# A change to a kernel

A Trainium2 kernel in raw Bass. Each change is traced through the code before it is run; then its result is given, and at the end why.

## The inputs

The reference program's inputs, by name, type and shape:

~~~text
L0_attn_x: float32 [16, 256, 128]
L0_attn_ln1_w: float32 [128]
L0_attn_ln1_b: float32 [128]
L0_attn_Wqk: float32 [32, 128]
L0_attn_bqk: float32 [32]
L0_attn_Wv: float32 [256, 128]
L0_attn_bv: float32 [256]
L0_attn_Wg: float32 [256, 128]
L0_attn_bg: float32 [256]
L0_attn_Wo: float32 [128, 256]
L0_attn_bo: float32 [128]
L0_attn_ln2_w: float32 [128]
L0_attn_ln2_b: float32 [128]
L0_attn_gamma: float32 [4, 32]
L0_attn_beta: float32 [4, 32]
L0_attn_pos_emb: float32 [65]
L0_ffn_Wr: float32 [128, 8]
L0_ffn_br: float32 [8]
L0_ffn_W1: float32 [8, 128, 512]
L0_ffn_b1: float32 [8, 512]
L0_ffn_g1: float32 [8, 512]
L0_ffn_be1: float32 [8, 512]
L0_ffn_W2: float32 [8, 512, 128]
L0_ffn_b2: float32 [8, 128]
L0_ffn_g2: float32 [8, 128]
L0_ffn_be2: float32 [8, 128]
L1_attn_Wd_q_w: float32 [128, 64]
L1_attn_Wd_q_b: float32 [64]
L1_attn_Wu_q_w: float32 [64, 128]
L1_attn_Wu_q_b: float32 [128]
L1_attn_Wq_r_w: float32 [64, 128]
L1_attn_Wq_r_b: float32 [128]
L1_attn_Wk_r_w: float32 [128, 128]
L1_attn_Wk_r_b: float32 [128]
L1_attn_Wd_kv_w: float32 [128, 64]
L1_attn_Wd_kv_b: float32 [64]
L1_attn_Wu_k_w: float32 [64, 128]
L1_attn_Wu_k_b: float32 [128]
L1_attn_Wu_v_w: float32 [64, 128]
L1_attn_Wu_v_b: float32 [128]
L1_attn_Wo_w: float32 [128, 128]
L1_attn_Wo_b: float32 [128]
L1_ffn_gate_w: float32 [8, 128]
L1_ffn_experts_gate_up: float32 [8, 352, 128]
L1_ffn_experts_down: float32 [8, 128, 176]
L1_ffn_shared_gate_w: float32 [352, 128]
L1_ffn_shared_up_w: float32 [352, 128]
L1_ffn_shared_down_w: float32 [128, 352]
L1_ffn_shared_expert_gate_w: float32 [1, 128]
~~~

## The kernel

This version passes the check below. Parts that the changes do not touch are left out, as marked.

~~~python
from collections import namedtuple
from contextlib import ExitStack
import numpy as np
import concourse.bass as bass
from concourse import mybir
F32 = mybir.dt.float32
F32R = mybir.dt.float32r
U32 = mybir.dt.uint32
I32 = mybir.dt.int32
ALU = mybir.AluOpType
ACT = mybir.ActivationFunctionType
AX = mybir.AxisListType
P = 128
B, S, D = 16, 256, 128
NT = B * S // P
# ... lines 16 to 19 left out
F = 512
# ... lines 21 to 27 left out
        self.sem, self.base = sem, 0
    def at(self, n):
        return n + self.base
# ... lines 31 to 41 left out
class Space:
    def __init__(self, tensor, at=0):
        self.tensor, self.at = tensor, at
    def take(self, parts, *shape):
        n = int(np.prod(shape))
        ap = self.tensor[0:parts, self.at:self.at + n]
        self.at += n
        assert self.at <= self.tensor.shape[1]
        names = "abcd"[:len(shape)]
        if len(shape) > 1:
            ap = ap.rearrange(f"p ({' '.join(names)}) -> p {' '.join(names)}", **dict(zip(names, shape)))
        return ap
# ... lines 54 to 67 left out
    per = 6 if twice else 2
# ... lines 69 to 90 left out
        ins = dve.tensor_scalar(xn[:, j, 0:width], p.X[:, g * n + j, 0:width], p.ln_mv[:, j, 0:1],
                                r[:, j:j + 1], ALU.subtract, ALU.mult)
    ins.then_inc(p.ln_free.sem, 1)
def x_transpose(pe, p, g, xn, bank, n=TG):
    pe.wait_ge(p.ln_free.sem, p.ln_free.at(g + 1))
    for j in range(n):
        ins = pe.transpose(bank[:, j * P:(j + 1) * P], xn[:, j, :], p.ident)
# ... lines 98 to 112 left out
        ins = pe.matmul(out, p.xl[:, par, c], wh, start=False, stop=True)
    ins.then_inc(p.lg.sem, 1)
def router_exp(act, p, g):
    act.wait_ge(p.rt1.sem, p.rt1.at(10 * g + 6))
    act.activation(p.rt_e[:], p.rt_d[:], ACT.Exp).then_inc(p.rte.sem, 1)
# ... lines 118 to 151 left out
REGION = B * S + P
# ... lines 153 to 161 left out
        ins = pe.transpose(p.bk[6][:, j * P:(j + 1) * P], xn[:, par, j, :], p.ident)
# ... lines 163 to 165 left out
        ins = pe.matmul(p.bk[4][:, j * NL:j * NL + n_log], p.xT[:, j * P:(j + 1) * P], p.wr_f[:, 0:n_log],
                        start=True, stop=True)
# ... lines 168 to 172 left out
    pe.matmul(out, p.before, m, start=True, stop=False)
# ... lines 174 to 181 left out
def route_exp_act(act, p, g):
    act.wait_ge(p.route_top.sem, p.route_top.at(10 * g + 6))
    act.activation(p.rt_e[:], p.rt_d[:], ACT.Exp).then_inc(p.route_e.sem, 1)
def route_stats_dve(dve, p, g, par, first=False):
    if not first:
# ... lines 187 to 199 left out
def route_apply_dve(dve, p, g, par, xn, width, first=False):
    if not first:
# ... lines 202 to 204 left out
        ins = dve.tensor_scalar(xn[:, par, j, 0:width], p.X[:, g * TG + j, 0:width], p.route_mv[:, par, j, 0:1],
                                p.route_r[:, par, j:j + 1], ALU.subtract, ALU.mult)
# ... lines 207 to 336 left out
    for par in range(2):
# ... lines 338 to 350 left out
    for row in rows:
        sp.dma_start(p.xs[bass.ds(row, P), :], p.zeros[:]).then_inc(p.zeroed.sem, 16)
def tiles_load_sp(sp, p, k, par, first=False):
    rows = [sp.value_load(p.tile_row[0:1, bass.ds(k * TG + j, 1)], min_val=0, max_val=XS_ROWS - P) for j in range(TG)]
    if first:
# ... lines 356 to 360 left out
    for j, row in enumerate(rows):
# ... lines 362 to 391 left out
        ins = pe.transpose(p.bk[6][:, j * P:(j + 1) * P], p.slots[:, par, j, :], p.ident)
# ... lines 393 to 402 left out
def moe_t2(pe, p, k, j, first):
    pe.wait_ge(p.act_r.sem, p.act_r.at(4 * k + j + 1))
    if not first or j >= 2:
        pe.wait_ge(p.act_t.sem, p.act_t.at(4 * k + j - 1))
    for c in range(FC):
        ins = pe.transpose(p.bk[2 + j % 2][:, c * P:(c + 1) * P], p.r[:, j, c * P:(c + 1) * P], p.ident)
# ... lines 409 to 412 left out
        ins = pe.matmul(p.bk[4 + par][:, j * P:(j + 1) * P], p.rT[:, j % 2, c * P:(c + 1) * P],
                        p.w2c[:, bass.ds((e * FC + c) * D, D)], start=(c == 0), stop=(c == FC - 1))
    ins.then_inc(p.outl.sem, 1)
def moe_pe_unit(pe, p, k, par, first=False, ahead=True, last=False):
    word = unit_word(pe, p, k)
    for j in range(TG):
        moe_t2(pe, p, k, j, first and par == 0)
        if j == 0 and not (first and par == 0):
            moe_t3(pe, p, k - 1, expert_of(word, 0), 1 - par, TG - 1)
        if j == 1 and not first:
# ... lines 423 to 433 left out
def moe_experts_pe(pe, p):
# ... lines 435 to 440 left out
    for k in range(2):
        moe_pe_unit(pe, p, k, k, first=True)
# ... lines 443 to 453 left out
def moe_act_unit(act, p, k, par, ahead=True, last=False):
# ... lines 455 to 486 left out
def moe_b(dve, p, k, par, first=False):
# ... lines 488 to 490 left out
    if not first:
# ... lines 492 to 512 left out
def moe_dve_unit(dve, p, k, par, ahead=True):
# ... lines 514 to 518 left out
def moe_experts_dve(dve, p):
# ... lines 520 to 526 left out
    moe_b(dve, p, 0, 0, first=True)
# ... lines 528 to 530 left out
    moe_b(dve, p, 1, 1, first=True)
# ... lines 532 to 551 left out
def moe_u(eng, p, k, par, passed, done, first=False):
    word = unit_word(eng, p, k)
    eng.wait_ge(p.dve_c.sem, p.dve_c.at(NC * k + NC))
    if not first:
        eng.wait_ge(p.ystored[par].sem, p.ystored[par].at(8 * (k - par)))
    for n, table in enumerate((p.g2b, p.be2b)):
# ... lines 558 to 564 left out
def moe_pool_unit(pool, p, k, par, first=False):
    moe_r(pool, p, k, par)
    moe_u(pool, p, k - 2, par, p.pool_passed, p.pl_u, first)
    moe_g(pool, p, k - 1, 1 - par)
def moe_experts_pool(pool, p):
# ... lines 570 to 572 left out
    for k in range(2, 4):
        moe_pool_unit(pool, p, k, k % 2, first=True)
# ... lines 575 to 580 left out
def moe_pe_group(pe, p, g, par, weights, last=False):
# ... lines 582 to 611 left out
def moe_dve_group(dve, p, g, par, weights, first=False, ahead=2):
# ... lines 613 to 615 left out
    if ahead >= 1:
        route_apply_dve(dve, p, g + 1, 1 - par, p.xn, P - 1, first)
# ... lines 618 to 624 left out
def moe_dve(dve, p, weights, prepare):
# ... lines 626 to 633 left out
    moe_dve_group(dve, p, 0, 0, weights, first=True)
# ... lines 635 to 649 left out
def moe_pool_group(pool, p, g, par, ahead=True):
# ... lines 651 to 704 left out
        ins = pe.matmul(p.bk[0][:, 0:D], p.ones_f[:], p.w2c[:, bass.ds((e * FC + c) * D, D)],
                        start=(c == 0), stop=(c == FC - 1))
# ... lines 707 to 709 left out
        ins = pe.matmul(p.bk[2][:, 0:D], p.be1s[:, c * P:(c + 1) * P], p.sc[:, bass.ds((e * FC + c) * D, D)],
                        start=(c == 0), stop=(c == FC - 1))
# ... lines 712 to 725 left out
    for w_h, w_l, bank, done, freed in ((p.wgh, p.wgl, p.bk[c % 2], p.gt_rows, p.silu_d),
                                        (p.wuh, p.wul, p.bk[2 + c % 2], p.up_rows, p.hid_d)):
# ... lines 728 to 741 left out
        ins = pe.transpose(p.bk[6][:, j * P:(j + 1) * P], f32(p.gw[:, j, :]), p.ident)
# ... lines 743 to 747 left out
    bank = p.bk[4 if routed else 5]
# ... lines 749 to 753 left out
        ins = pe.matmul(bank[:, j * P:(j + 1) * P], p.hT[0:m, c % HRING, j * P:(j + 1) * P],
                        p.wd[0:m, c * D:(c + 1) * D], start=(c in (0, NRC) and j == 0),
                        stop=(c in (NRC - 1, NCH - 1)), skip_group_check=True)
# ... lines 757 to 800 left out
def router_shared_exp(act, p, g):
    act.activation(p.rt_g[:], p.rt_l[:, :, E], ACT.Exp, scale=-1.0).then_inc(p.rtg.sem, 1)
# ... lines 803 to 928 left out
NB2 = 2
NQ = 2 * QK
def ga_project_pe(pe, p, b):
    pe.wait_ge(p.ga_xc.sem, p.ga_xc.at(b + 1))
    pe.wait_ge(p.ga_qk.sem, p.ga_qk.at(b))
    pe.matmul(p.bk[0][:, S:2 * S], p.ga_w[:, 0:2 * NQ], p.ga_xa[:], start=True, stop=True).then_inc(p.ga_qkp.sem, 1)
# ... lines 935 to 949 left out
        ins = pe.transpose(p.bk[7][:, q * P:(q + 1) * P], p.ga_g[:, q // 2, (q % 2) * P:(q % 2 + 1) * P], p.ident)
# ... lines 951 to 959 left out
def ga_warm_pe(pe, p, n):
    for _ in range(n):
        pe.matmul(p.bk[5][:, 0:S], p.w1h[:, 0:P], p.w1h[:, 0:S], start=True, stop=True)
def ga_pe_element(pe, p, b, par, behind=True, last=False):
# ... lines 964 to 967 left out
    for t in range(NB2):
        c = slice(t * P, (t + 1) * P)
        ins = pe.matmul(p.bk[4][:, S + t * P:S + (t + 1) * P], rp[0:QK, 1, c], rp[0:QK, 0, c], start=True, stop=True)
# ... lines 971 to 975 left out
        ins = pe.transpose(p.bk[6][:, t * NQ:(t + 1) * NQ], rp[:, 1, t * P:(t + 1) * P], p.ident[0:NQ, 0:NQ])
# ... lines 977 to 989 left out
        ins = pe.matmul(p.bk[4][0:NQ, 0:H], p.ga_k[:, t * NQ:(t + 1) * NQ], vg[:, t, 0:H],
                        start=(t == 0), stop=(t == NB2 - 1))
# ... lines 992 to 1003 left out
        ins = pe.matmul(o, rp[QK:NQ, 0, c], p.ga_s[QK:NQ, :], start=False, stop=True)
# ... lines 1005 to 1018 left out
def ga_x_act(act, p, b):
    act.wait_ge(p.xt.sem, p.xt.at(b + 1))
    act.wait_ge(p.ga_vgp.sem, p.ga_vgp.at(NB2 * b))
    act.activation(p.ga_xa[:], p.bk[0][:, 0:S], ACT.Copy).then_inc(p.ga_xc.sem, 1)
def ga_silu_act(act, p, b, par):
    act.wait_ge(p.ga_qkp.sem, p.ga_qkp.at(b + 1))
    act.wait_ge(p.ga_hd.sem, p.ga_hd.at(b))
    act.activation(p.ga_q[:], p.bk[0][:, S:2 * S], ACT.Silu).then_inc(p.ga_qk.sem, 1)
# ... lines 1027 to 1034 left out
def ga_act_element(act, p, b, par, behind=True, last=False):
# ... lines 1036 to 1042 left out
    act.activation(p.ga_s, p.bk[4][0:NQ, 0:H], ACT.Copy, scale=1.0 / S).then_inc(p.ga_kv.sem, 1)
# ... lines 1044 to 1056 left out
def ga_heads_dve(dve, p, b):
    dve.wait_ge(p.ga_qk.sem, p.ga_qk.at(b + 1))
    dve.wait_ge(p.ga_sw.sem, p.ga_sw.at(b))
    dve.tensor_tensor(p.ga_h[:], p.ga_q[:].unsqueeze(1).to_broadcast([P, 2, S]), p.ga_rt[:], ALU.mult)\
# ... lines 1061 to 1065 left out
def ga_moments_dve(dve, p, b):
    dve.wait_ge(p.ga_wop.sem, p.ga_wop.at(b + 1))
    dve.wait_ge(p.ga_x.sem, p.ga_x.at(NB2 * b))
    dve.tensor_tensor(p.ga_yy, p.bk[7][:, 0:S].rearrange("p (t d) -> p t d", t=NB2),
# ... lines 1070 to 1089 left out
def ga_dve_element(dve, p, b, par, behind=2, last=False, more=True, group=None):
    dve.wait_ge(p.ga_scp.sem, p.ga_scp.at(b + 1))
    dve.scalar_tensor_tensor(out=p.ga_a1, in0=p.bk[4][:, S:2 * S].rearrange("p (t k) -> p t k", t=NB2),
# ... lines 1093 to 1104 left out
    if more:
# ... lines 1106 to 1112 left out
    if more:
# ... lines 1114 to 1116 left out
def ga_dve_pair(dve, p, i, first=False, last=False):
    ga_dve_element(dve, p, 2 * i, 0, behind=0 if first else 2, more=not last, group=None if last else i + 1)
    ga_dve_element(dve, p, 2 * i + 1, 1, behind=1 if first else 2, last=last, more=not last)
def ga_dve(dve, p):
    combine_dve(dve, p, 0, p.ga_taken)
    dve.wait_ge(p.comb.sem, p.comb.at(TOP * TG))
    ln_stats(dve, p, 0, NB2)
    ln_apply(dve, p, 0, p.xn[:, 0], P - 1, NB2, True)
    ln_stats(dve, p, 1, NB2)
    ga_heads_dve(dve, p, 0)
    ga_turned_dve(dve, p, 0, 0)
    ln_apply(dve, p, 1, p.xn[:, 0], P - 1, NB2, True)
    ga_dve_pair(dve, p, 0, first=True)
    with dve.Fori(1, B // 2 - 1) as i:
        ga_dve_pair(dve, p, i)
    ga_dve_pair(dve, p, B // 2 - 1, last=True)
    ga_residual_dve(dve, p, B - 2)
    ga_moments_dve(dve, p, B - 1)
    ga_residual_dve(dve, p, B - 1)
def ga_out_pool(pool, p, b):
    pool.wait_ge(p.ga_y.sem, p.ga_y.at(5 * b + 5))
    pool.tensor_tensor(p.ga_ve, p.ga_mv[:, :, 1], p.eps8[:, 0:NB2], ALU.add).then_inc(p.ga_rs.sem, 1)
    pool.wait_ge(p.ga_rs.sem, p.ga_rs.at(2 * b + 1))
    pool.tensor_tensor(p.ga_sc, p.ga_ve, p.neg_half[:, 0:NB2], ALU.pow).then_inc(p.ga_rs.sem, 1)
    x = p.X[:, bass.ds(b * NB2, NB2), :]
    pool.tensor_tensor(x, x, p.ga_b2[:].unsqueeze(1).to_broadcast([P, NB2, D]), ALU.add).then_inc(p.ga_px.sem, 1)
def ga_pool_pair(pool, p, i, first=False, ahead=True, more=True):
    if ahead:
        combine_rows_pool(pool, p, i + 2)
    for k in range(TOP):
        if more:
            ln_scale(pool, p, 2 * i + k + 2, NB2, True)
        if ahead:
            combine_pool(pool, p, i + 2, p.ga_taken, k)
        if not (first and k == 0):
            ga_out_pool(pool, p, 2 * i + k - 1)
def ga_pool(pool, p):
    combine_begin_pool(pool, p, p.ga_taken)
    ln_scale(pool, p, 0, NB2, True)
    ln_scale(pool, p, 1, NB2, True)
    combine_group_pool(pool, p, 1, p.ga_taken)
    ga_pool_pair(pool, p, 0, first=True)
    with pool.Fori(1, NG - 2) as i:
        ga_pool_pair(pool, p, i)
    ga_pool_pair(pool, p, NG - 2, ahead=False)
    ga_pool_pair(pool, p, NG - 1, ahead=False, more=False)
    ga_out_pool(pool, p, B - 1)
def ga_bias_pool(pool, p):
    pool.wait_ge(p.dma_ga.sem, p.dma_ga.at(p.nga))
    pool.tensor_tensor(p.ga_bias[:], p.ga_bias[:], p.ga_mask[:], ALU.add).then_inc(p.gab.sem, 1)
def ga_weights_pe(pe, p):
    pe.wait_ge(p.dma_ga.sem, p.dma_ga.at(p.nga))
    for n, c in enumerate((slice(0, 2 * NQ), slice(2 * NQ, NW))):
        out = p.bk[n][:, 0:c.stop - c.start]
        pe.matmul(out, p.ga_ln_b[:], p.ga_w[:, c], start=True, stop=False)
        ins = pe.matmul(out, p.e_last[:], p.ga_brow[:, c], start=False, stop=True)
    ins.then_inc(p.gaw.sem, 1)
    pe.wait_ge(p.gar.sem, p.gar.at(4))
    pe.matmul(p.bk[3][0:NQ, :], p.ga_fold[:], flat(p.ga_h[:]), start=True, stop=True).then_inc(p.gar.sem, 1)
    pe.wait_ge(p.gaw.sem, p.gaw.at(6))
    pe.wait_ge(p.gar.sem, p.gar.at(6))
def ga_weights_dve(dve, p):
    dve.wait_ge(p.dma_ga.sem, p.dma_ga.at(p.nga))
    dve.wait_ge(p.gaw.sem, p.gaw.at(1))
    dve.tensor_scalar(p.ga_w[:], p.ga_w[:], p.ga_ln_w[:, 0:1], None, ALU.mult).then_inc(p.gaw.sem, 1)
    dve.tensor_scalar(p.ga_last[:], p.ga_last[:], p.ga_ln_w[:, 1:2], None, ALU.mult).then_inc(p.gaw.sem, 1)
    dve.wait_ge(p.gaw.sem, p.gaw.at(3))
    dve.tensor_tensor(p.ga_w[:], p.ga_w[:], p.ga_last[:], ALU.subtract).then_inc(p.gaw.sem, 1)
    dve.wait_ge(p.gaw.sem, p.gaw.at(4))
    dve.tensor_tensor(p.ga_w[:, 0:2 * NQ], p.ga_w[:, 0:2 * NQ], p.bk[0][:, 0:2 * NQ], ALU.add).then_inc(p.gaw.sem, 1)
    dve.tensor_tensor(p.ga_w[:, 2 * NQ:], p.ga_w[:, 2 * NQ:], p.bk[1][:], ALU.add).then_inc(p.gaw.sem, 1)
    for n in range(2):
        dve.tensor_scalar(p.ga_h[:, n, :], p.ga_trig[:], p.ga_gb[:, 2 * n + 1:2 * n + 2], None, ALU.mult)\
           .then_inc(p.gar.sem, 1)
        dve.tensor_scalar(p.ga_rt[:, n, :], p.ga_trig[:], p.ga_gb[:, 2 * n:2 * n + 1], None, ALU.mult)\
           .then_inc(p.gar.sem, 1)
    dve.wait_ge(p.gar.sem, p.gar.at(5))
    dve.tensor_copy(flat(p.ga_rb[:]), p.bk[3][0:NQ, :]).then_inc(p.gar.sem, 1)
    dve.wait_ge(p.gar.sem, p.gar.at(6))
NH, HD = 16, 8
HR = 32
HQ = P // HR
NHQ = NH // HQ
NPROD = 3 * HD
LATENT = 64
ATT_SCALE = 1.0 / float(np.sqrt(NH + 2 * LATENT))
SEARCH_BANKS = (1, 2, 5)
HALF_BANKS = (6, 0)
OUT_BANKS = (5, 6)
LAG = 2
NS1 = 12
def at_x_pe(pe, p, b):
    pe.wait_ge(p.at_kr.sem, p.at_kr.at(b))
    x_transpose(pe, p, b, p.xn[:, 0], p.bk[0], NB2)
def at_latent_pe(pe, p, b):
    pe.wait_ge(p.at_xc.sem, p.at_xc.at(b + 1))
    pe.matmul(p.bk[0][:, S:2 * S], p.at_w[:, 0:P], p.at_xa, start=True, stop=True).then_inc(p.at_ctp.sem, 1)
def at_kr_pe(pe, p, b):
    pe.wait_ge(p.at_ct.sem, p.at_ct.at(b + 1))
    for t in range(NB2):
        c = slice(t * P, (t + 1) * P)
        ins = pe.matmul(p.bk[0][:, c], p.at_xa[:, c], p.at_w[:, P:2 * P], start=True, stop=True)
    ins.then_inc(p.at_krp.sem, 1)
def at_project_pe(pe, p, b):
    pe.wait_ge(p.at_mx.sem, p.at_mx.at(NH * b))
    for n in range(2):
        r = slice(n * LATENT, (n + 1) * LATENT)
        for t in range(NB2):
            ins = pe.matmul(p.bk[1 + n][:, 2 * t * D:2 * (t + 1) * D], p.at_c[r, t * P:(t + 1) * P], p.at_u[r, :],
                            start=True, stop=True)
        ins.then_inc(p.at_prp.sem, 1)
def at_turn_pe(pe, p, t, which, bank):
    for q in range(NHQ):
        src = p.at_sk[:, which, t, q * HQ:(q + 1) * HQ, :].rearrange("p h r -> p (h r)")
        ins = pe.transpose(bank[:, q * P:(q + 1) * P], src, p.ident)
    return ins
def at_keys_pe(pe, p, b):
    pe.wait_ge(p.at_q.sem, p.at_q.at(NS1 * (b + 1)))
    pe.wait_ge(p.at_hc.sem, p.at_hc.at(2 * b + 2))
    for t in range(NB2):
        at_turn_pe(pe, p, t, 1, p.bk[1 + t]).then_inc(p.at_ktp.sem, 1)
def at_queries_pe(pe, p, b):
    for t in range(NB2):
        pe.wait_ge(p.at_kt.sem, p.at_kt.at(NB2 * b + t + 1))
        at_turn_pe(pe, p, t, 0, p.bk[1 + t]).then_inc(p.at_qtp.sem, 1)
def at_maxima_rows_pe(pe, p, b, half):
    pe.wait_ge(p.at_nm.sem, p.at_nm.at(4 * b + 2 * half + 2))
    bank = p.bk[HALF_BANKS[half]]
    for q in range(NHQ // 2):
        for t in range(NB2):
            src = p.at_sk[:, 0, t, half * NH // 2 + q * HQ:half * NH // 2 + (q + 1) * HQ, :].rearrange("p h r -> p (h r)")
            ins = pe.transpose(bank[:, q * S + t * P:q * S + (t + 1) * P], src, p.ident)
    ins.then_inc(p.at_q2p.sem, 1)
def searched(f):
    half, f = divmod(f, NH // 2)
    t, m = divmod(f, HQ)
    return t, half * HQ + m
def head_rows(h, n):
    return slice(HR * (h % HQ), HR * (h % HQ) + n)
def at_search_pe(pe, p, b, par, f):
    t, pair = searched(f)
    if f == 0:
        pe.wait_ge(p.at_qt.sem, p.at_qt.at(NB2 * b + NB2))
    if f >= 3:
        pe.wait_ge(p.at_mx.sem, p.at_mx.at(NH * b + f - 2))
    for n in range(2):
        h = pair % HQ + HQ * (2 * (pair // HQ) + n)
        r = head_rows(h, NPROD)
        ins = pe.matmul(p.bk[SEARCH_BANKS[f % 3]][:, n * S:(n + 1) * S], p.at_qT[r, h // HQ, t * P:(t + 1) * P],
                        p.at_kT[par][r, h // HQ, :], start=True, stop=True)
    ins.then_inc(p.at_s1.sem, 1)
def at_scores_pe(pe, p, b, par, h):
# ... lines 1269 to 1280 stand in the diff
        pe.wait_ge(p.at_op.sem, p.at_op.at(2 * b + a // 8))
    o = p.bk[7][HR * (a % HQ):HR * (a % HQ + 1), (a // HQ) % 2 * S:((a // HQ) % 2 + 1) * S]
    for t in range(NB2):
        ins = pe.matmul(o, p.at_v[:, par, t, a, :], p.at_e[:, a % 4, t * S:(t + 1) * S],
                        start=(t == 0), stop=(t == NB2 - 1))
    ins.then_inc(p.at_av.sem, 1)
def at_out_turn_pe(pe, p, b):
    if not isinstance(b, int) or b >= 1:
        pe.wait_ge(p.at_x.sem, p.at_x.at(b))
    pe.wait_ge(p.at_op.sem, p.at_op.at(2 * b + 2))
    for t in range(NB2):
        for q in range(NHQ):
            ins = pe.transpose(p.bk[OUT_BANKS[t]][:, q * P:(q + 1) * P], p.at_o[:, q, t * P:(t + 1) * P], p.ident)
    ins.then_inc(p.at_otp.sem, 1)
def at_out_back_pe(pe, p, b):
    pe.wait_ge(p.at_on.sem, p.at_on.at(4 * b + 4))
    for t in range(NB2):
        ins = pe.transpose(p.bk[6][:, t * P:(t + 1) * P], p.at_n[:, t, :], p.ident)
    ins.then_inc(p.at_tp.sem, 1)
def at_out_pe(pe, p, b):
    pe.wait_ge(p.at_ot.sem, p.at_ot.at(b + 1))
    for t in range(NB2):
        ins = pe.matmul(p.bk[6][:, S + t * P:S + (t + 1) * P], p.at_t[:, t * P:(t + 1) * P], p.at_wo, start=True, stop=True)
# ... lines 1304 to 1310 stand in the diff
        if h == 1:
            pe.wait_ge(p.at_kr.sem, p.at_kr.at(b + min(ahead, 1) + 1))
            at_maxima_rows_pe(pe, p, b, 1)
        if behind:
            if h == 2:
                at_out_turn_pe(pe, p, b - 1)
            elif h == 6:
                at_out_back_pe(pe, p, b - 1)
            elif h == 8:
                at_out_pe(pe, p, b - 1)
        if ahead >= 1:
            if h == 3:
                at_keys_pe(pe, p, b + 1)
            elif h == 5:
                at_queries_pe(pe, p, b + 1)
            if 7 <= h < NH - 1:
                for f in range(2 * (h - 7), 2 * (h - 6)):
                    at_search_pe(pe, p, b + 1, 1 - par, f)
            if h == 12:
                at_maxima_rows_pe(pe, p, b + 1, 0)
        if ahead >= 2:
            if h == 4:
                pe.wait_ge(p.at_q2.sem, p.at_q2.at(2 * b + 2))
                at_x_pe(pe, p, b + 2)
            elif h == 7:
                at_latent_pe(pe, p, b + 2)
            elif h == 9:
                at_kr_pe(pe, p, b + 2)
            elif h == NH + LAG - 1:
                at_project_pe(pe, p, b + 2)
def at_pe(pe, p):
    for b in range(2):
        at_x_pe(pe, p, b)
        at_latent_pe(pe, p, b)
        at_kr_pe(pe, p, b)
        if b == 0:
            pe.wait_ge(p.at_init.sem, p.at_init.at(5))
            at_project_pe(pe, p, 0)
            at_keys_pe(pe, p, 0)
            at_queries_pe(pe, p, 0)
    for f in range(NH):
        at_search_pe(pe, p, 0, 0, f)
    at_project_pe(pe, p, 1)
    at_maxima_rows_pe(pe, p, 0, 0)
    at_pe_element(pe, p, 0, 0, behind=False)
    at_pe_element(pe, p, 1, 1)
    with pe.Fori(1, B // 2 - 1) as i:
        at_pe_element(pe, p, 2 * i, 0)
        at_pe_element(pe, p, 2 * i + 1, 1)
    at_pe_element(pe, p, B - 2, 0, ahead=1)
    at_pe_element(pe, p, B - 1, 1, ahead=0)
    at_out_turn_pe(pe, p, B - 1)
    at_out_back_pe(pe, p, B - 1)
    at_out_pe(pe, p, B - 1)
def at_x_act(act, p, b):
    act.wait_ge(p.xt.sem, p.xt.at(b + 1))
    act.wait_ge(p.at_krp.sem, p.at_krp.at(b))
    act.activation(p.at_xa, p.bk[0][:, 0:S], ACT.Copy).then_inc(p.at_xc.sem, 1)
def at_latent_act(act, p, b):
    act.wait_ge(p.at_ctp.sem, p.at_ctp.at(b + 1))
    act.wait_ge(p.at_prp.sem, p.at_prp.at(2 * b))
    act.activation(p.at_c, p.bk[0][:, S:2 * S], ACT.Copy).then_inc(p.at_ct.sem, 1)
def at_kr_act(act, p, b):
    act.wait_ge(p.at_krp.sem, p.at_krp.at(b + 1))
    act.wait_ge(p.at_q.sem, p.at_q.at(NS1 * b))
    act.activation(p.at_r[:, 1], p.bk[0][:, 0:S].rearrange("p (t d) -> p t d", t=NB2), ACT.Copy)\
       .then_inc(p.at_kr.sem, 1)
def at_parts_act(act, p, b):
    act.wait_ge(p.at_q.sem, p.at_q.at(NS1 * b + 10))
    for which, c in ((0, HD), (1, 2 * HD)):
        act.activation(p.at_sk_r[:, which, :, :, c:c + HD], p.at_sk[:, which, :, :, 0:HD], ACT.Copy)\
           .then_inc(p.at_hc.sem, 1)
def at_turned_act(act, src, dst, t):
    return act.activation(dst[:, :, t * P:(t + 1) * P], src[:].rearrange("p (q t) -> p q t", q=NHQ), ACT.Copy)
def at_keys_act(act, p, b, par):
    for t in range(NB2):
        act.wait_ge(p.at_ktp.sem, p.at_ktp.at(NB2 * b + t + 1))
        at_turned_act(act, p.bk[1 + t], p.at_kT[par], t).then_inc(p.at_kt.sem, 1)
def at_queries_act(act, p, b):
    for t in range(NB2):
        act.wait_ge(p.at_qtp.sem, p.at_qtp.at(NB2 * b + t + 1))
        at_turned_act(act, p.bk[1 + t], p.at_qT, t).then_inc(p.at_qt.sem, 1)
def at_maxima_rows_act(act, p, b, half):
    act.wait_ge(p.at_q2p.sem, p.at_q2p.at(2 * b + half + 1))
    act.activation(flat(p.at_qT2[:, half * NHQ // 2:(half + 1) * NHQ // 2, :]), p.bk[HALF_BANKS[half]][:], ACT.Copy)\
       .then_inc(p.at_q2.sem, 1)
def at_heads_out_act(act, p, b, half):
    act.wait_ge(p.at_av.sem, p.at_av.at(NH * b + 8 * half + 8))
    act.activation(flat(p.at_o[:, 2 * half:2 * half + 2, :]), p.bk[7][:], ACT.Copy).then_inc(p.at_op.sem, 1)
def at_out_act(act, p, b):
    act.wait_ge(p.at_tp.sem, p.at_tp.at(b + 1))
    act.activation(p.at_t, p.bk[6][:, 0:S], ACT.Copy).then_inc(p.at_ot.sem, 1)
def at_act_element(act, p, b, par, behind=True, ahead=2):
    for h in range(NH):
        act.wait_ge(p.at_s2.sem, p.at_s2.at(NH * b + h + 1))
        if h >= 4:
            act.wait_ge(p.at_av.sem, p.at_av.at(NH * b + h - 3))
        act.activation(p.at_e[:, h % 4, :], p.bk[3 + h % 2][:], ACT.Exp, scale=ATT_SCALE).then_inc(p.at_ex.sem, 1)
        if h == 1:
            at_maxima_rows_act(act, p, b, 1)
        if h == 7 + LAG:
            at_heads_out_act(act, p, b, 0)
        if ahead >= 1:
            if h == 2:
                at_parts_act(act, p, b + 1)
            elif h == 4:
                at_keys_act(act, p, b + 1, 1 - par)
            elif h == 6:
                at_queries_act(act, p, b + 1)
            elif h == 12:
                at_maxima_rows_act(act, p, b + 1, 0)
        if ahead >= 2:
            if h == 5:
                at_x_act(act, p, b + 2)
            elif h == 8:
                at_latent_act(act, p, b + 2)
            elif h == 10:
                at_kr_act(act, p, b + 2)
        if behind and h == 7:
            at_out_act(act, p, b - 1)
    at_heads_out_act(act, p, b, 1)
def at_act(act, p):
    for b in range(2):
        at_x_act(act, p, b)
        at_latent_act(act, p, b)
        at_kr_act(act, p, b)
        if b == 0:
            act.wait_ge(p.at_init.sem, p.at_init.at(5))
            at_parts_act(act, p, 0)
            at_keys_act(act, p, 0, 0)
            at_queries_act(act, p, 0)
    at_maxima_rows_act(act, p, 0, 0)
    at_act_element(act, p, 0, 0, behind=False)
    at_act_element(act, p, 1, 1)
    with act.Fori(1, B // 2 - 1) as i:
        at_act_element(act, p, 2 * i, 0)
        at_act_element(act, p, 2 * i + 1, 1)
    at_act_element(act, p, B - 2, 0, ahead=1)
    at_act_element(act, p, B - 1, 1, ahead=0)
    at_out_act(act, p, B - 1)
def at_project_dve(dve, p, b, par):
    n = NS1 * b
    heads = "p t (h d) -> p t h d"
    for m, dst in ((0, p.at_r[:, 0]), (1, p.at_s[:, 0]), (2, p.at_s[:, 1]), (3, p.at_v[:, par, :, :, 0:HD])):
        dve.wait_ge(p.at_prp.sem, p.at_prp.at(2 * b + m // 2 + 1))
        src = p.bk[1 + m // 2][:].rearrange("p (t d) -> p t d", t=NB2)[:, :, (m % 2) * D:(m % 2 + 1) * D]
        bias = p.at_b[:, m * D:(m + 1) * D].unsqueeze(1).to_broadcast([P, NB2, D])
        if m == 3:
            src, bias = src.rearrange(heads, d=HD), bias.rearrange(heads, d=HD)
        dve.tensor_tensor(dst, src, bias, ALU.add).then_inc(p.at_q.sem, 1)
    dve.wait_ge(p.at_kr.sem, p.at_kr.at(b + 1))
    dve.wait_ge(p.at_q.sem, p.at_q.at(n + 4))
    r, t1, t2 = (x.rearrange("p w t d -> p w (t d)") for x in (p.at_r, p.at_t1, p.at_t2))
    pairs = "p w (i two) -> p w i two"
    rp, tp = r.rearrange(pairs, two=2), t2.rearrange(pairs, two=2)
    dve.tensor_tensor(t1, r, p.at_cos.unsqueeze(1).to_broadcast([P, 2, S]), ALU.mult).then_inc(p.at_q.sem, 1)
    for k in range(2):
        sin = p.at_sin[:, k, :].unsqueeze(1).to_broadcast([P, 2, S // 2])
        dve.tensor_tensor(tp[:, :, :, k], rp[:, :, :, 1 - k], sin, ALU.mult).then_inc(p.at_q.sem, 1)
    dve.wait_ge(p.at_q.sem, p.at_q.at(n + 7))
    dve.tensor_tensor(t1, t1, t2, ALU.add).then_inc(p.at_q.sem, 1)
    dve.wait_ge(p.at_q.sem, p.at_q.at(n + 8))
    dve.tensor_tensor(t1, t1, p.at_s.rearrange("p w t d -> p w (t d)"), ALU.add).then_inc(p.at_q.sem, 1)
def at_parts_dve(dve, p, b):
    n = NS1 * b
    dve.wait_ge(p.at_q.sem, p.at_q.at(n + 9))
    dve.wait_ge(p.at_q2p.sem, p.at_q2p.at(2 * b))
    qk = p.at_t1.rearrange("p w t (h d) -> p w t h d", d=HD)
    dve.tensor_copy(p.at_sk_r.rearrange("p w t h r -> p (w t h) r")[:, :, 0:HD],
                    p.at_t1.rearrange("p w t (h d) -> p (w t h) d", d=HD)).then_inc(p.at_q.sem, 1)
    dve.wait_ge(p.at_q.sem, p.at_q.at(n + 10))
    for which, c in ((0, 2 * HD), (1, HD)):
        dve.tensor_tensor(p.at_sk_r[:, which, :, :, c:c + HD], qk[:, which], p.at_sk[:, which, :, :, 0:HD],
                          ALU.subtract).then_inc(p.at_q.sem, 1)
def at_search_dve(dve, p, b, f):
    t, pair = searched(f)
    q = 2 * (pair // HQ)
    dve.wait_ge(p.at_s1.sem, p.at_s1.at(NH * b + f + 1))
    dve.tensor_reduce(p.at_m[:, t, :].rearrange("p (q r) -> p q r", r=HQ)[:, q:q + 2, pair % HQ],
                      p.bk[SEARCH_BANKS[f % 3]][:].rearrange("p (h k) -> p h k", h=2), AX.X, ALU.max, negate=True)\
       .then_inc(p.at_mx.sem, 1)
def at_maxima_rows_dve(dve, p, b, half):
    h = slice(half * NH // 2, (half + 1) * NH // 2)
    dve.wait_ge(p.at_mx.sem, p.at_mx.at(NH * b + (half + 1) * NH // 2))
    dve.tensor_copy(p.at_sk_r[:, 0, :, h, NPROD], p.at_m[:, :, h]).then_inc(p.at_nm.sem, 1)
    dve.wait_ge(p.at_nm.sem, p.at_nm.at(4 * b + 2 * half + 1))
    dve.tensor_tensor(p.at_sk_r[:, 0, :, h, NPROD + 1], p.at_m[:, :, h], p.at_sk[:, 0, :, h, NPROD], ALU.subtract)\
       .then_inc(p.at_nm.sem, 1)
def at_searches_dve(dve, p, b, fs):
    for f in fs:
        at_search_dve(dve, p, b, f)
        if f % (NH // 2) == NH // 2 - 1:
            at_maxima_rows_dve(dve, p, b, f // (NH // 2))
def at_norm_dve(dve, p, b):
    dve.wait_ge(p.at_otp.sem, p.at_otp.at(b + 1))
    for t in range(NB2):
        o = p.bk[OUT_BANKS[t]][:].rearrange("p (h r) -> p h r", r=HR)
        dve.reciprocal(p.at_rc[:, t, :], o[:, :, HD]).then_inc(p.at_on.sem, 1)
    dve.wait_ge(p.at_on.sem, p.at_on.at(4 * b + 2))
    for t in range(NB2):
        o = p.bk[OUT_BANKS[t]][:].rearrange("p (h r) -> p h r", r=HR)
        dve.tensor_tensor(p.at_n[:, t, :].rearrange("p (h d) -> p h d", d=HD), o[:, :, 0:HD],
                          p.at_rc[:, t, :].unsqueeze(2).to_broadcast([P, NH, HD]), ALU.mult).then_inc(p.at_on.sem, 1)
# ... lines 1514 to 1516 left out
def at_out_dve(dve, p, b):
# ... lines 1518 to 1520 left out
    dve.tensor_tensor(x, x, p.bk[6][:, S:2 * S].rearrange("p (t d) -> p t d", t=NB2), ALU.add).then_inc(p.at_x.sem, 1)
def at_dve_element(dve, p, b, par, behind=True, ahead=2, stats=True):
# ... lines 1523 to 1535 left out
    if ahead >= 1:
        at_searches_dve(dve, p, b + 1, range(2, NH))
    if ahead >= 2:
        at_project_dve(dve, p, b + 2, par)
def at_dve(dve, p):
# ... lines 1541 to 1547 left out
    at_searches_dve(dve, p, 0, range(NH))
# ... lines 1549 to 1561 left out
def at_pool(pool, p):
    pool.memset(p.at_sk[:], 0.0).then_inc(p.at_init.sem, 1)
    pool.memset(p.at_v[:], 0.0).then_inc(p.at_init.sem, 1)
    pool.wait_ge(p.at_init.sem, p.at_init.at(2))
    pool.memset(p.at_sk[:, 1, :, :, NPROD:NPROD + 2], 1.0).then_inc(p.at_init.sem, 1)
    for par in range(2):
        pool.memset(p.at_v[:, par, :, :, HD], 1.0).then_inc(p.at_init.sem, 1)
# ... lines 1569 to 1583 left out
USES = {
# ... lines 1585 to 1587 left out
    "gau": dict(_COMB, ln_free=B, ln_stat=2 * NT, ln_rs=6 * B, xt=B, ln_both=B, ga_xc=B, ga_qk=B, ga_qkp=B, ga_vg=2 * B,
                ga_vgp=2 * B, ga_hd=B, ga_sw=B, ga_rp=B, ga_lk=B, ga_lkp=B, ga_scp=B, ga_at=2 * B, ga_kv=B,
                ga_kvp=B, ga_o=B, ga_op=B, ga_ot=B, ga_otp=B, ga_y=5 * B, ga_wop=B, ga_rs=2 * B, ga_yn=NB2 * B, ga_px=B, ga_x=NB2 * B),
    "mla": dict(ln_free=B, ln_stat=2 * NT, ln_rs=2 * B, xt=B, at_xc=B, at_ctp=B, at_ct=B, at_krp=B, at_kr=B,
                at_prp=2 * B, at_q=NS1 * B, at_hc=2 * B, at_ktp=2 * B, at_kt=2 * B, at_qtp=2 * B, at_qt=2 * B,
                at_s1=NH * B, at_mx=NH * B, at_nm=4 * B, at_q2p=2 * B, at_q2=2 * B, at_s2=NH * B, at_ex=NH * B,
                at_av=NH * B, at_op=2 * B, at_otp=B, at_on=4 * B, at_tp=B, at_ot=B, at_wp=B, at_x1=B, at_x=B,
                at_init=5),
    "swiglu": dict(_PREP, **_COMB, gt_rows=NCH * NG, up_rows=NCH * NG, silu_d=NCH * NG, hid_d=NCH * NG, rtg=NG, rt3=2 * NG,
                   r_d=NG, r_add=NG, sh_d=NG, sh_add=TG * NG, spread=NRC * NG, mul_d=NRC * NG, gw_d=2 * NG, gwt=NG, wt_d=NG),
}
PHASES = ["moe", "gau", "moe", "swiglu", "mla", "swiglu"]
LOADS = ["xload0", "xload", "dma_tables", "dma_first", "dma_rest", "dma_norm", "dma_sw", "dma_ga", "dma_at", "dma_spread"]
ONCE = ["const", "tail0", "wrouter", "wts", "wcopy", "wlast", "wshift", "wpe", "wsw", "gab", "gaw", "gar", "atw", "phase_end", "stored",
        "pe_passed", "dve_passed", "pool_passed", "sel_r", "gw_zero"]
NW = 2 * NQ + 2 * H
TABLES = dict(ident=P, before=P, iota8=E, region0=E, tile0=NT, upto8=E * E, iota72=SLOT_TILES, places=2 * TG,
              neg_but_last=1, wr_f=E, wr_last=E, g1=E * FC, be1=E * FC)
TENSORS = {
    "X": ([P, NT, D], F32),
    "w1h": ([P, E * F], F32R), "w1l": ([P, E * F], F32R), "w2c": ([P, E * F], F32),
    "sa": ([P, E * F], F32), "sb_": ([P, E * F], F32), "sc": ([P, E * F], F32),
    "c2b": ([P, E * D], F32), "g2b": ([P, E * D], F32),
    "be2b": ([P, E * D], F32),
    "tables": ([P, sum(TABLES.values())], F32), "ones_f": ([P, P], F32), "ones_1": ([P, P], F32),
    "neg_half": ([P, 8], F32), "eps8": ([P, 8], F32), "zeros": ([P, D], F32),
    "ln_st": ([P, TG, 6], F32), "ln_mv": ([P, TG, 2], F32), "ln_ve": ([P, TG], F32), "ln_r": ([P, TG], F32),
    "ln_r2": ([P, TG], F32), "route_st": ([P, 2, TG, 6], F32),
    "route_mv": ([P, 2, TG, 2], F32), "route_ve": ([P, 2, TG], F32), "route_r": ([P, 2, TG], F32), "xn": ([P, 2, TG, D], F32), "xf": ([P, TG, D], F32),
    "xh": ([P, 2, W], F32R), "xl": ([P, 2, W], F32R),
    "rt_l": ([P, TG, NL], F32), "rt_m": ([P, TG, 8], F32), "rt_i": ([P, TG, 8], U32), "rt_d": ([P, TG, E], F32),
    "rt_e": ([P, TG, E], F32), "rt_s0": ([P, TG, E], F32), "rt_s1": ([P, TG, E], F32), "rt_z": ([P, TG], F32),
    "rt_r": ([P, TG], F32), "rt_g": ([P, TG], F32),
    "rt_q": ([P, TG, E], F32), "rt_c": ([P, E], F32), "rt_t": ([P, TOP, TG, E], F32), "chosen": ([P, TG, E], F32),
    "counts": ([P, E], F32), "sel": ([P, TOP, NT, E], F32), "row": ([P, TOP, NT], F32), "weight": ([P, NT, TOP], F32),
    "send_row": ([P, 2, TOP, TG], U32), "take_row": ([P, TOP, TG], U32), "out_row": ([P, TOP, NT], U32),
    "en": ([P, E], F32), "e_gt": ([P, E, NT], F32), "e_zero": ([P, E], F32), "e_nt": ([P, E], F32),
    "e_upto": ([P, E, E], F32), "e_skip": ([P, E], F32), "e_cum": ([P, E], F32), "e_first": ([P, E], F32),
    "e_move": ([P, E], F32), "zero_row": ([P, E], I32),
    "t_ex": ([P, SLOT_TILES], F32), "t_exw": ([P, SLOT_TILES + 2 * TG], F32),
    "t_row": ([P, SLOT_TILES], F32), "tile_row": ([P, SLOT_TILES], I32), "t_pack": ([P, 2, UNITS, TG], F32),
    "t_word": ([P, 2, UNITS], F32), "word": ([P, UNITS], I32),
    "c_row": ([P, TOP * NT], F32),
    "gate1": ([P, 2, TG, E1], F32),
    "st1": ([P, 2, TG, 6], F32), "mv1": ([P, 2, TG, 2], F32), "rs1": ([P, 2, TG], F32), "ve1": ([P, 2, TG], F32),
    "st2": ([P, TG, 6], F32), "mv2": ([P, 2, TG, 2], F32), "ve2": ([P, TG], F32), "rs2": ([P, 2, TG], F32),
    "wgh": ([P, ROWS], F32R), "wgl": ([P, ROWS], F32R), "wuh": ([P, ROWS], F32R), "wul": ([P, ROWS], F32R),
    "wd": ([P, DOWN], F32), "wT": ([P, W], F32R), "wr1_f": ([P, NL], F32), "wr1h": ([P, NL], F32R), "wr1l": ([P, NL], F32R),
    "ga_w": ([P, NW], F32), "ga_last": ([P, NW], F32), "ga_ln_w": ([P, 2], F32), "ga_ln_b": ([P, P], F32),
    "ga_brow": ([1, NW], F32), "e_last": ([1, P], F32), "ga_gb": ([P, 4], F32), "ga_trig": ([P, S], F32),
    "ga_rt": ([P, 2, S], F32), "ga_rb": ([NQ, 2, S], F32), "ga_fold": ([P, NQ], F32), "ga_wo": ([P, 2 * D], F32), "ga_bo": ([P, D], F32),
    "ga_w2": ([P, D], F32), "ga_b2": ([P, D], F32), "ga_bias": ([P, P], F32), "ga_mask": ([P, P], F32),
}
def named(what, **parts):
    return namedtuple(what, parts)(**parts)
def work_space(t):
    at = Space(t.tables)
    w = {n: at.take(P, cols) for n, cols in TABLES.items()}
    at = Space(t.sb_)
    w.update(r=at.take(P, TG, F), rT=at.take(P, 2, F), y=at.take(P, 2, TG, D))
    at = Space(t.sc)
    w.update(yo=at.take(P, 2, TG, D), slots=at.take(P, 2, TG, D), t_ge=at.take(P, SLOT_TILES, E),
             t_skip=at.take(P, SLOT_TILES, E), c_move=at.take(P, TOP * NT, E), xT=flat(t.xf[:]), be1s=t.wd[:, 0:F], w1_last=t.sb_[0:1, :],
             c2s=t.sc[:].rearrange("p (e f) -> p e f", f=F)[:, :, 0:D],
             ga_taken=(flat(t.xf[:]), t.sel[:].rearrange("p k t e -> p (k t e)")))
    at = Space(t.sb_, 2 * W)
    w.update(sw_taken=(at.take(P, W), at.take(P, W)))
    w.update(sel_e=t.w1l[:, 0:NRC * P], sel_raw=t.sa[:, 0:NRC * P], gw=t.xn[:, 1].bitcast(F32R))
    w.update(hT=Space(t.sc).take(P, HRING, W), sg=Space(t.sb_).take(P, 2, W))
    at = Space(t.sb_)
    w.update(ga_xa=at.take(P, S), ga_q=at.take(P, S), ga_h=at.take(P, 2, S), ga_r=at.take(NQ, 2, 2, S), ga_k=at.take(P, P), ga_s=at.take(NQ, H))
    at = Space(t.sc)
    w.update(ga_v=at.take(P, 2, NB2, 2 * H), ga_a1=at.take(P, NB2, P), ga_a=at.take(P, NB2, P),
             ga_g=at.take(P, NB2, H), ga_t=at.take(P, 4 * P))
    at = Space(t.sa, 2 * ROWS)
    w.update(ga_yy=at.take(P, NB2, D), ga_z=at.take(P, NB2, D), ga_st=at.take(P, NB2, 6), ga_mv=at.take(P, NB2, 2),
             ga_ve=at.take(P, NB2), ga_sc=at.take(P, NB2))
    at = Space(t.w2c)
    w.update(at_w=at.take(P, 2 * P), at_last=at.take(P, 2 * P), at_u=at.take(P, 2 * D), at_b=at.take(P, 4 * D),
             at_wo=at.take(P, D), at_bo=at.take(P, D), at_cos=at.take(P, S), at_sin=at.take(P, 2, S // 2))
    at = Space(t.w1h)
    w.update(at_qT=at.take(P, NHQ, S), at_qT2=at.take(P, NHQ, S))
    at = Space(t.sa)
    w.update(at_e=at.take(P, 4, NB2 * S), at_sk=at.take(P, 2, NB2, NH, HR))
    w.update(at_sk_r=w["at_sk"].bitcast(F32R))
    at = Space(t.sb_)
    w.update(at_v=at.take(P, 2, NB2, NH, HR), at_xa=at.take(P, S), at_c=at.take(P, S), at_r=at.take(P, 2, NB2, D),
             at_s=at.take(P, 2, NB2, D), at_t1=at.take(P, 2, NB2, D))
    at = Space(t.sc)
    w.update(at_t2=at.take(P, 2, NB2, D), at_o=at.take(P, NHQ, S), at_n=at.take(P, NB2, D), at_t=at.take(P, S),
             at_m=at.take(P, NB2, NH), at_rc=at.take(P, NB2, NH))
    w.update(at_kT=[x[:].rearrange("p a (b s) -> p (a b) s", s=S) for x in (t.xh, t.xl)])
    return w
def load(sp, dst, src, sem):
    shape = list(dst.shape)
    sp.dma_start(dst, src if src.shape[0] == shape[0] else src.to_broadcast(shape)).then_inc(sem, 16)
def build(nc, io, phases=PHASES):
    with ExitStack() as ctx:
        tally = {n: Tally(ctx.enter_context(nc.semaphore(n)))
                 for n in LOADS + ONCE + sorted({n for uses in USES.values() for n in uses})}
        tensors = {n: ctx.enter_context(nc.sbuf_tensor("sb_" + n, shape, dt)) for n, (shape, dt) in TENSORS.items()}
        t = named("Tensors", **tensors)
        w = work_space(t)
        ga_loads = [(t.ga_w[:], "ga_raw"), (t.ga_last[:], "ga_last"), (t.ga_ln_w[:, 0:1], "ga_ln_w"),
                    (t.ga_ln_w[:, 1:2], "ga_ln_w_last"), (t.ga_ln_b[:], "ga_ln_b"), (t.ga_brow[:], "ga_brow"),
                    (t.e_last[:], "e_last"), (t.ga_gb[:], "ga_gb"), (t.ga_trig[:], "ga_trig"), (t.ga_fold[:], "ga_fold"),
                    (t.ga_wo[:], "ga_wo"), (t.ga_bo[:], "ga_bo"), (t.ga_w2[:], "ga_w2"),
                    (t.ga_b2[:], "ga_b2"), (t.ga_bias[:], "ga_bias"), (t.ga_mask[:], "ga_mask")]
        at_loads = [(w["at_w"], "at_w"), (w["at_last"], "at_last"), (w["at_u"], "at_u"), (w["at_b"], "at_b"),
                    (w["at_wo"], "at_wo"), (w["at_bo"], "at_bo"), (w["at_cos"], "at_cos"), (w["at_sin"], "at_sin")]
        scratch = {"xs": nc.dram_tensor("xs", (XS_ROWS, D), F32).ap(), "ys": nc.dram_tensor("ys", (SLOT_TILES * P, D), F32).ap()}
        pairs = {n: (tally[n + "_even"], tally[n + "_odd"]) for n in ("sent", "loaded", "ystored")}
        p = named("Program", phases=phases, tally=tally, nga=16 * len(ga_loads),
                  nat=16 * len(at_loads), bk=[ctx.enter_context(nc.psum_tensor(f"bk{i}", [P, 512], F32)) for i in range(8)],
                  **tally, **tensors, **scratch, **pairs, **w)
        block = ctx.enter_context(nc.Block())
        @block.sync
        def _(sp):
            sp.dma_start(p.tables[:], io["tables"]).then_inc(p.dma_tables.sem, 16)
            sp.dma_start(p.w1_last, io["w1_last"]).then_inc(p.dma_tables.sem, 16)
            first, rest = slice(0, F), slice(F, E * F)
            for c, sem in ((first, p.dma_first), (rest, p.dma_rest)):
                sp.dma_start(p.sa[:, c], io["w1"][:, c]).then_inc(sem.sem, 16)
                sp.dma_start(p.sc[:, c], io["w2"][:, c]).then_inc(sem.sem, 16)
            load(sp, p.c2b[:], io["b2"], p.dma_rest.sem)
            load(sp, p.g2b[:], io["g2"], p.dma_norm.sem)
            load(sp, p.be2b[:], io["be2"], p.dma_norm.sem)
            sp.wait_ge(p.const.sem, p.const.at(NCONST))
            for q in range(E):
                sp.dma_start(p.xs[E * REGION + q * P:E * REGION + (q + 1) * P, :], p.zeros[:]).then_inc(p.tail0.sem, 16)
            for dst, n in ga_loads:
                load(sp, dst, io[n], p.dma_ga.sem)
            sp.wait_ge(p.tail0.sem, p.tail0.at(16 * E))
            for n, phase in enumerate(p.phases):
                begin(sp, p, n)
                if "moe" not in p.phases[n:] and (n == 0 or p.phases[n - 1] == "moe"):
                    for dst, src in at_loads:
                        load(sp, dst, io[src], p.dma_at.sem)
                if phase == "swiglu" and phase not in p.phases[:n]:
                    sp.dma_start(p.sel_raw, io["w_e"]).then_inc(p.dma_spread.sem, 16)
                if phase == "moe":
                    moe_sp(sp, p)
                    if "moe" not in p.phases[:n]:
                        sp.wait_ge(p.wts.sem, p.wts.at(NWT * E))
                        sp.wait_ge(p.wcopy.sem, p.wcopy.at(3 * E))
                        sp.dma_start(p.sa[:, 0:2 * ROWS], io["w_gu"]).then_inc(p.dma_sw.sem, 16)
                        sp.dma_start(p.wr1_f[:], io["w_r1"]).then_inc(p.dma_sw.sem, 16)
                        sp.dma_start(p.wd[:], io["w_d"]).then_inc(p.dma_sw.sem, 16)
            sp.wait_ge(p.phase_end.sem, p.phase_end.at(ENGINES * len(p.phases)))
            out = io["out"].rearrange("(t p) d -> p t d", p=P)
            sp.dma_start(out, p.X[:]).then_inc(p.stored.sem, 16)
            sp.wait_ge(p.stored.sem, p.stored.at(16))
        @block.gpsimd
        def _(pool):
            pool.memset(p.neg_half[:], -0.5).then_inc(p.const.sem, 1)
            pool.memset(p.ones_f[:], 1.0 / F).then_inc(p.const.sem, 1)
            pool.memset(p.xn[:], 1.0).then_inc(p.const.sem, 1)
            pool.memset(p.eps8[:], EPS).then_inc(p.const.sem, 1)
            pool.memset(p.ones_1[:], 1.0).then_inc(p.const.sem, 1)
            pool.memset(p.zeros[:], 0.0).then_inc(p.const.sem, 1)
            pool.memset(p.t_exw[:], 0.0).then_inc(p.const.sem, 1)
            pool.wait_ge(p.const.sem, p.const.at(NCONST))
            for n, phase in enumerate(p.phases):
                begin(pool, p, n)
                if phase == "moe":
                    moe_pool(pool, p)
                elif phase == "gau":
# ... lines 1755 to 1764 left out
        def _(act):
# ... lines 1766 to 1780 left out
        def _(dve):
# ... lines 1782 to 1804 left out
        def _(pe):
# ... lines 1806 to 1861 left out
def gated_unit_layout(inp):
# ... lines 1863 to 1873 left out
    angle = np.arange(S, dtype=np.float32)[:, None] * freq[None]
# ... lines 1875 to 1879 left out
    same = (i[:, None] // GROUP) == (i[None] // GROUP)
# ... lines 1881 to 1891 left out
def latent_attention_layout(inp):
# ... lines 1893 to 1897 left out
    angle = np.arange(S, dtype=np.float32)[:, None] * theta[None]
# ... lines 1899 to 1907 left out
def layout(inputs):
    inp = {n: np.asarray(a) for n, a in inputs.items()}
    out = {"x": inp["L0_attn_x"].reshape(B * S, D)}
    for part in (first_mixture_layout, second_mixture_layout, gated_unit_layout, latent_attention_layout):
        out.update(part(inp))
    return {n: np.ascontiguousarray(a) for n, a in out.items()}
def kernel(**inputs):
# ... lines 1915 to 1919 left out
    io["out"] = nc.dram_tensor("out", (B * S, D), F32, kind="ExternalOutput").ap()
    build(nc, io)
    r = run_bass_kernel_spmd(nc, [arrays], core_ids=[0])
    return r.results[0]["out"].reshape(B, S, D)
~~~

## The check

Each version is built for the chip and then run in the instruction-level simulator with its race detector on. The run must end, and the outputs must be finite and agree with the reference within bounds. A version can fail by a data race, a semaphore race, a deadlock, NaN or inf, wrong values, a read of memory that it has not written, or a refusal by the build. The simulator fills memory that was never written with NaN and refuses most reads of bytes that still belong to an earlier tile.

## Change 1, to the kernel above

~~~diff
--- before.py
+++ after.py
@@ -1269,12 +1269,14 @@
     if h % (NH // 2) == 0:
         pe.wait_ge(p.at_q2.sem, p.at_q2.at(2 * b + 2 * h // NH + 1))
     if h >= 2:
-        pe.wait_ge(p.at_ex.sem, p.at_ex.at(NH * b + h - 1))
-    r = head_rows(h, NPROD + 2)
-    for t in range(NB2):
-        ins = pe.matmul(p.bk[3 + h % 2][:, t * S:(t + 1) * S], p.at_kT[par][r, h // HQ, t * P:(t + 1) * P],
-                        p.at_qT2[r, h // HQ, :], start=True, stop=True)
-    ins.then_inc(p.at_s2.sem, 1)
+        pe.wait_ge(p.at_ex.sem, p.at_ex.at(NH * b + h))
+    for t in range(NB2):
+        for n in range(2):
+            r, q = head_rows(h + n, NPROD + 2), (h + n) // HQ
+            ins = pe.matmul(p.bk[3 + n][:, t * S:(t + 1) * S], p.at_kT[par][r, q, t * P:(t + 1) * P],
+                            p.at_qT2[r, q, :], start=True, stop=True)
+            if t == NB2 - 1:
+                ins.then_inc(p.at_s2.sem, 1)
 def at_values_pe(pe, p, b, par, a):
     pe.wait_ge(p.at_ex.sem, p.at_ex.at(NH * b + a + 1))
     if a % 8 == 0:
@@ -1304,7 +1306,7 @@
     ins.then_inc(p.at_wp.sem, 1)
 def at_pe_element(pe, p, b, par, behind=True, ahead=2):
     for h in range(NH + LAG):
-        if h < NH:
+        if h < NH and h % 2 == 0:
             at_scores_pe(pe, p, b, par, h)
         if h >= LAG:
             at_values_pe(pe, p, b, par, h - LAG)
~~~

### Trace

1. The diff, in order.
 - In `at_scores_pe`, the `at_ex` wait for h >= 2 rises from `NH * b + h - 1` to `NH * b + h`.
 - One call now issues four matmuls, t outer and n inner, for heads h and h+1. They write banks `3 + n` and read `at_kT[par]` and `at_qT2`. Each head's t=1 matmul increments `at_s2`.
 - In `at_pe_element`, the call is made only for even h below 16.

2. Bank and head agreement. The consumer reads `p.bk[3 + h % 2][:]`. Calls have h = 0, 2, ..., 14, so n=0 is an even head in bank 3 and n=1 an odd head in bank 4. For h=6 these are heads 6 and 7, with q = 6//4 = 1 and 7//4 = 1, and rows 64:90 and 96:122. For h=14 they are heads 14 and 15, with q = 3. No pair straddles a multiple of 4 or goes past head 15. The columns are `t * S:(t + 1) * S`, 0:256 and 256:512, as before. The operands keep their dtype and memory, with K = 26.

3. Semaphore counts. Eight calls give two increments each, 16 per element, which agrees with `at_s2=NH * B`. Head h's t=1 matmul comes third and head h+1's comes fourth, so the values run 16b+h+1, then 16b+h+2. ACT waits for `NH * b + h + 1` before head h. The Trainium skill (TensorE) states that matmuls start and end in program order, so the third matmul's increment also covers the first, head h's t=0. Both increments come from one engine's queue, so no wait can be met by another producer.

4. Is a score bank overwritten while ACT still reads it? At h=2 the wait is 16b+2, so the exps of heads 0 and 1 are done and banks 3 and 4 are both free. At h=8 it is 16b+8, covering heads 6 and 7. At h=14 it is 16b+14, covering heads 12 and 13. At h=0 there is no `at_ex` wait, yet bank 4 held head 15 of the element before. That element's loop ends at step 17 with `at_values_pe(..., 15)`, which waits for `p.at_ex.at(NH * b + a + 1)` with a=15, all 16 exps. The same PE queue passes it first, so the reuse is ordered.

5. Can PE and ACT meet in one bank inside a pair? After the third matmul, ACT may read bank 3 while the fourth writes bank 4. Those are different banks, which the PSUM page allows.

6. Do the interleaved matmuls collide with each other? Heads h and h+1 use different row tiles (rows 0 and 32 for h=0), so they may overlap in the array. The PSUM page warns that two row tiles writing one bank and quadrant at once collide. Here row 0 goes only to bank 3 and row 32 only to bank 4, for both t. The next pair reaches those banks from rows 64 and 96 only after `at_ex` shows both earlier heads consumed, hence written. The printed matmuls in between use other banks: values in 7, searches in 1, 2 and 5, halves in 6 and 0. Each matmul is a closed group with `start=True, stop=True`. The t=1 clear in bank 3 removes bits and keeps the t=0 data, and nothing accumulates afterwards.

7. Odd heads are read one step earlier; are the sources written? At h=0 the wait is `at_q2` >= 2b+1, and heads 0 and 1 are both in half 0, `at_qT2[:, 0:2]`. At h=8, `2 * h // NH + 1` = 2, so the wait is 2b+2; heads 8 and 9 are both in half 1. `at_kT[par]` was complete before `at_queries_pe`, which waits for both `at_kt` counts. Overwrites: ACT rewrites half 0 of `at_qT2` after `at_q2p`, raised at PE step 12, past the reads of heads 0 to 7. Half 1 is rewritten for the next element after that element's step 1. The keys of b+1 go to `at_kT[1 - par]`, whose previous score reads ended in the previous element.

8. Does the stricter wait close a cycle with ACT? PE step h now needs exp(h-1), hence whatever ACT does after exp(h-2).
 - Step 2 needs exp 1, which needs `at_s2` 16b+2, raised at step 0. ACT's half-1 copy comes after exp 1.
 - Step 4 needs `at_parts_act(b+1)`. PE step 3 already waits for its two `at_hc` increments.
 - Step 6 needs `at_keys_act`, fed by step 3. PE step 5 already waits for `at_kt`.
 - Step 8 needs `at_x_act` (fed by step 4) and `at_queries_act` (fed by step 5). Search 0 at step 7 already waits for `at_qt`.
 - Step 10 needs `at_out_act` (fed by step 6) and `at_latent_act` (fed by step 7). PE step 9 already waits for `at_ct`.
 - Step 12 needs `at_kr_act(b+2)`: `at_krp` comes from step 9, and `at_q` at 12(b+2) is the value `at_keys_pe(b+1)` took at step 3.
 - Step 14 needs the half-0 copy, fed by step 12.
 None needs a PE step at or after the waiting one.

9. The ring `at_e` and the value side. ACT's exp(h-1) waits for `at_av` 16b+h-4, values through head h-5. Before step h, PE has issued values through h-3. For h=14 that is head 9 needed and head 11 issued. `at_heads_out_act(b, 0)` follows exp 9 and needs values 7, issued at step 9. Step 10's scores need only exp 9, and its `at_op` wait for a=8 comes after those scores. No cycle closes there.

10. DVE order and the edge elements. Lines 1523 to 1535, which order part of DVE's element, are left out. Step 8 shows that each DVE result behind a new wait was already required by an earlier PE wait, so the change adds no DVE dependence. With `ahead=1` or `ahead=0`, ACT has fewer interposed items and the chain only shortens. For `ahead=0`, steps 2 to 14 need exps plus the half-1 copy fed by step 1, `at_out_act` fed by step 6, and `at_heads_out_act(b, 0)` fed by step 9.

11. Weighing. The riskiest new access is the early write of bank 4 by the odd head. `pe.wait_ge(p.at_ex.sem, p.at_ex.at(NH * b + h))` closes it, and for h=0 the previous element's last value wait does. Each head keeps its products, rows and columns, so the values should not change. The forecast is a pass; the small remaining doubt is in the DVE lines left out.

Verdict before the run: it passes the check (chance of passing: 95 in 100).

### Result

The version passed the check. It also gave the right result on a Trainium2 chip.

## Why change 1 passed

A near version failed with a data race:

~~~text
PsumBankConflict: PSUM bank conflict (core 0): PE WRITE(bk3) and the earlier PE WRITE(bk3) both use PSUM bank 3, partitions 0-31, and nothing orders them: the earlier instruction is PE instruction #3996 and engine PE is only synchronized with PE instructions through #3995. PSUM collision: two Tensor Engine matmuls from different row tiles (stationary operands at SBUF partitions 0 and 32, tiling mode 32x128) write the same PSUM bank quadrant (partitions 0-127 and 0-127) without ordering. The PE array runs different row tiles of one tiling mode concurrently; on trn2 this is NRT error 1004 (PSUM_COLLISION) at 4 or more fp32 columns per matmul and silently wrong sums at 1-2 columns.
[cut]
~~~

From that version to this one (the hunks that bear on the fault; 4 others are left out):

~~~diff
--- before.py
+++ after.py
@@ -1271,19 +1270,19 @@
         pe.wait_ge(p.at_q2.sem, p.at_q2.at(2 * b + 2 * h // NH + 1))
     if h >= 2:
-        pe.wait_ge(p.at_ex.sem, p.at_ex.at(NH * b + h - 1))
-    first, t = h - h % 2, h % 2
-    for n in range(2):
-        r, q = head_rows(first + n, NPROD + 2), (first + n) // HQ
-        ins = pe.matmul(p.bk[3 + h % 2][:, n * S:(n + 1) * S], p.at_kT[par][r, q, t * P:(t + 1) * P],
-                        p.at_qT2[r, q, :], start=True, stop=True)
-    ins.then_inc(p.at_s2.sem, 1)
+        pe.wait_ge(p.at_ex.sem, p.at_ex.at(NH * b + h))
+    for t in range(NB2):
+        for n in range(2):
+            r, q = head_rows(h + n, NPROD + 2), (h + n) // HQ
+            ins = pe.matmul(p.bk[3 + n][:, t * S:(t + 1) * S], p.at_kT[par][r, q, t * P:(t + 1) * P],
+                            p.at_qT2[r, q, :], start=True, stop=True)
+            if t == NB2 - 1:
+                ins.then_inc(p.at_s2.sem, 1)
 def at_values_pe(pe, p, b, par, a):
-    first, n = a - a % 2, a % 2
-    pe.wait_ge(p.at_ex.sem, p.at_ex.at(NH * b + first + 2))
+    pe.wait_ge(p.at_ex.sem, p.at_ex.at(NH * b + a + 1))
     if a % 8 == 0:
         pe.wait_ge(p.at_op.sem, p.at_op.at(2 * b + a // 8))
     o = p.bk[7][HR * (a % HQ):HR * (a % HQ + 1), (a // HQ) % 2 * S:((a // HQ) % 2 + 1) * S]
     for t in range(NB2):
-        ins = pe.matmul(o, p.at_v[:, par, t, a, :], p.at_e[(first + t) % ERING][:, n * S:(n + 1) * S],
+        ins = pe.matmul(o, p.at_v[:, par, t, a, :], p.at_e[:, a % 4, t * S:(t + 1) * S],
                         start=(t == 0), stop=(t == NB2 - 1))
     ins.then_inc(p.at_av.sem, 1)
~~~

The easiest place to break was two neighbouring heads in flight together. For h=0, `head_rows` gives rows 0:26 and 32:58, which are different row tiles that the PE array may run concurrently. The new call keeps them apart with `p.bk[3 + n][:, t * S:(t + 1) * S]`: head 0 writes only bank 3 and head 1 only bank 4, for both t. Within the call, a bank is written twice only from the same row tile. The next pair brings rows 64 and 96 to those banks, but `p.at_ex.at(NH * b + h)` first shows that both earlier heads were written and read. At h=0 the previous element's last value wait does this.

The near version wrote `p.bk[3 + h % 2][:, n * S:(n + 1) * S]` inside its n loop. Both heads of a pair therefore went to one bank, in different columns, with nothing between them. Its message names bank 3 with stationary operands at partitions 0 and 32. That fits the two n matmuls of an even-h call whose pair starts at a multiple of 4. The exact pair is likely, since the later instruction's number is not printed.

The rule is in both the message and the PSUM page: different row tiles must not write one bank quadrant at once, and disjoint columns do not help. The original call wrote one head from one row tile per bank.

The trace in hindsight. Step 6 decided it: it applied the row-tile collision rule to the interleaved pair and found one bank per row tile, with `at_ex` before any other row tile reuses the bank. Step 4 supplied the counts behind that, including the h=0 case. Steps 8 and 9 checked that the stricter wait closes no cycle, and their counts hold. Step 10 rested partly on left-out DVE lines. The passing run settles that no deadlock arises from them in this version, and the chip run gave the right result too.

To carry over. When matmuls of several heads are interleaved, list row tile and PSUM bank for each. Two row tiles of one tiling mode may follow each other without a wait or an explicit drain only if their bank quadrants differ, and separate columns of one bank are not enough.
